# A change to a kernel

A Trainium2 kernel in raw Bass. Each change is traced through the code before it is run; then its result is given, and at the end why.

## The inputs

From the reference program:

~~~python
kernel_name = 'mk_xattn_ffn_d4_seqx_r8_1cff67'
~~~

The reference program's inputs, by name, type and shape:

~~~text
x: float32 [2, 256, 512]
ctx_4096: float32 [2, 512, 512]
mask_BxSxS2_ff0: float32 [2, 256, 512]
mask_SxS2_bk0: bool [256, 512]
L0_xattn_wq: float32 [512, 4096]
L0_xattn_wk: float32 [512, 1024]
L0_xattn_wv: float32 [512, 1024]
L0_xattn_wo: float32 [4096, 512]
L0_ffn_w12: float32 [1024, 512]
L0_ffn_b12: float32 [1024]
L0_ffn_w3: float32 [512, 512]
L0_ffn_b3: float32 [512]
L1_xattn_Wq: float32 [1536, 512]
L1_xattn_Wk: float32 [384, 512]
L1_xattn_Wv: float32 [384, 512]
L1_xattn_Wo: float32 [512, 1536]
L1_ffn_W_base: float32 [512, 512]
L1_ffn_b_base: float32 [512]
L1_ffn_W_router: float32 [8, 512]
L1_ffn_b_router: float32 [8]
L1_ffn_lora_A: float32 [8, 512, 16]
L1_ffn_lora_B: float32 [8, 16, 512]
L2_xattn_Wq: float32 [512, 4096]
L2_xattn_Wk: float32 [512, 512]
L2_xattn_Wv: float32 [512, 512]
L2_xattn_Wo: float32 [4096, 512]
L2_ffn_A: float32 [64, 16, 512]
L2_ffn_B: float32 [64, 512, 16]
L2_ffn_Wr: float32 [64, 512]
L3_xattn_w_q: float32 [512, 512]
L3_xattn_w_k: float32 [128, 512]
L3_xattn_w_v: float32 [128, 512]
L3_xattn_w_out: float32 [512, 512]
L3_ffn_W1: float32 [2048, 512]
L3_ffn_b1: float32 [2048]
L3_ffn_W2: float32 [512, 2048]
L3_ffn_b2: float32 [512]
~~~

## The kernel

This version passes the check below. Parts that the changes do not touch are left out, as marked.

~~~python
from contextlib import ExitStack
import numpy as np
import concourse.bass as bass
from concourse import mybir
ALU = mybir.AluOpType
ACT = mybir.ActivationFunctionType
AX = mybir.AxisListType
F32 = mybir.dt.float32
F32R = mybir.dt.float32r
BF16 = mybir.dt.bfloat16
U8 = mybir.dt.uint8
P = 128
B, SQ, SK, D = 2, 256, 512, 512
T = B * SQ
C = B * SK
DK = D // P
TT = T // P
HG = 4
# ... lines 19 to 23 left out
class Layer:
    def __init__(self, name, groups, hd, self_keys, kv_every, rope):
        self.name, self.groups, self.hd, self.kv_every, self.rope = name, groups, hd, kv_every, rope
        self.self_keys = self_keys
        self.keys = SK + (SQ if self_keys else 0)
        self.kt = self.keys // P
        self.parts = 3 if self_keys else 2
        self.early = 2
        self.kv_tiles = 3 * self.parts
# ... lines 33 to 38 stand in the diff
TILES = 2 * B * HG
UNITS = B * HG
PIPE = TILES + 4
def program(nc, A, out):
    ctx = ExitStack()
    with ctx:
# ... lines 45 to 49 left out
        def sem(name):
            return ctx.enter_context(nc.semaphore(name))
# ... lines 52 to 55 left out
        W = {"q": [at("wq_hi", [P, 4, 512], F32R, 64), at("wq_lo", [P, 4, 512], F32R, 72)],
             "o": [at("wo_hi", [P, 4, 512], F32R, 80), at("wo_lo", [P, 4, 512], F32R, 88)],
             "kv": [at("wkv_hi", [P, 4, 256], F32R, 96), at("wkv_lo", [P, 4, 256], F32R, 100)]}
        raw_big = at("raw_big", [P, 4, 512], F32, 104)
        raw_kv = at("raw_kv", [P, 4, 256], F32, 112)
        RAW = {"q": raw_big, "o": raw_big, "kv": raw_kv}
# ... lines 62 to 96 left out
        SP = {l.name: attention_space(l) for l in (L0, L1, L2)}
# ... lines 98 to 178 left out
        ps_o = ctx.enter_context(nc.psum_tensor("ps_o", [P, 512], F32))
        turn_banks = [ps_t[0], ps_t[1], ps_t[2], ps_o]
        ring = [ps_s[:, i, :] for i in range(4)]
        s_const = sem("const_in")
        s_x = sem("x_in")
# ... lines 184 to 189 stand in the diff
        s_rstd = sem("rstd_ready")
        s_xn = sem("xn_ready")
        w_in = {r: sem(f"w_{r}_in") for r in ("q", "kv", "o", "f")}
        w_rdy = {r: sem(f"w_{r}_split") for r in ("q", "kv", "o", "f")}
        g_full = sem("gemm_tile_full")
        g_hi = sem("gemm_tile_hi_out")
        g_free = sem("gemm_tile_out")
# ... lines 197 to 209 left out
        s_olo = sem("attention_out_lo")
# ... lines 211 to 215 left out
        class Start:
            def __init__(self, g, hi, tile, piece, unit, q, kv, o):
                self.g, self.hi, self.tile, self.piece, self.unit = g, hi, tile, piece, unit
                self.q, self.kv, self.o = q, kv, o
        counts = {n: 0 for n in ("g", "hi", "tile", "piece", "unit", "q", "kv", "o")}
        START = {}
        def phase(name, **adds):
            START[name] = Start(**counts)
            for k, v in adds.items():
                counts[k] += v
        def attention_counts(l):
# ... lines 227 to 233 stand in the diff
        phase("ln1", g=4, hi=4)
        phase("f0", g=8 + 4, hi=0, q=1, o=1)
        phase("ln2", g=4, hi=4)
        attention_counts(L1)
        phase("ln3", g=4, hi=4)
        phase("f1", g=4 + 4 + 1 + 4, hi=1, q=1, kv=1, o=1)
        phase("ln4", g=4, hi=4)
        attention_counts(L2)
        phase("ln5", g=4, hi=4)
        phase("f2", g=1 + 8 + 8 + 4, hi=8, q=2, kv=1, o=1)
        phase("ln6", g=4, hi=4)
        phase("l3", q=2, kv=2, o=2)
        phase("ln7", g=4, hi=4)
        phase("f3", q=4, o=4)
        def passes(pe, o, a, b, start, stop):
            pe.matmul(o, a[0], b[0], start=start, stop=False)
            pe.matmul(o, a[0], b[1], start=False, stop=False)
            return pe.matmul(o, a[1], b[0], start=False, stop=stop)
        def planes(t, *index):
            return [p[index] for p in t]
        def load(sp, role, n, src, before, parts=P, cols=512, tiles=4):
# ... lines 255 to 268 stand in the diff
        def split_all(pool, role, n, used, parts=P, cols=512):
            for piece in range(4):
                split(pool, role, n, used, piece, parts, cols)
        class Norm:
            def __init__(self, i):
                self.i, self.c = i, START[f"ln{i}"]
            def dve(self, e, link):
                if self.i:
                    e.wait_ge(g_free, self.c.g)
# ... lines 278 to 315 left out
            def act(self, e):
                if self.i == 0:
                    for d in range(DK):
                        e.wait_ge(s_xfull, d + 1)
                        e.activation(xT[0][:, d, :], turn_banks[d][:, :], ACT.Copy).then_inc(s_xhi, 1)
# ... lines 321 to 324 left out
        def split_context(e, b):
            for d in range(DK):
                e.wait_ge(s_chi, DK * b + d + 1)
# ... lines 328 to 332 left out
        def turn_pe(e, src, g, banks):
            for d in range(4):
                if g + d > 3:
                    e.wait_ge(g_free, g + d - 3)
# ... lines 337 to 339 left out
        def hi_act(e, dst, src, g, scale=1.0):
            e.wait_ge(g_full, g + 1)
            e.activation(dst, src, ACT.Copy, scale=scale).then_inc(g_hi, 1)
        def lo_dve(e, dst, hi, src, hin, scale=1.0):
            e.wait_ge(g_hi, hin + 1)
            if scale == 1.0:
                e.tensor_tensor(dst, src, hi.bitcast(F32), ALU.subtract).then_inc(g_free, 1)
                return
            e.scalar_tensor_tensor(out=dst, in0=src, scalar=scale, in1=hi.bitcast(F32),
                                   op0=ALU.mult, op1=ALU.subtract).then_inc(g_free, 1)
# ... lines 350 to 354 left out
                lo_dve(e, dst[1][:, d, :], dst[0][:, d, :], banks[d][:, :], hi + d)
        class Job:
            def __init__(self, n, kind, g, i, own, end):
                self.n, self.kind, self.g, self.i, self.own, self.end = n, kind, g, i, own, end
                self.width = SQ if own else 512
# ... lines 360 to 375 stand in the diff
            "l1": "k1@0 K1@2 V1@2 v1@4 o0@5 o1@7 o2@9 o3@10 o0@14 o1@16",
            "l2": "o0@1 o1@3 o2@6 o3@9 o0@13 o1@15",
        }
        class Attention:
            def __init__(self, l, A, first_before, free=None):
                self.free = free
                self.l, self.s, self.c = l, SP[l.name], START[l.name]
                self.wkv, self.wq, self.wo = A[l.name + "_wkv"], A[l.name + "_wq"], A[l.name + "_wo"]
                self.first_before = first_before
                self.kvs = l.groups // l.kv_every
                self.N = l.groups * TILES
                self.place()
            def place(self):
                l = self.l
                self.jobs, self.parts, self.ended, self.values = [], {}, {}, {}
                def job(name, g, slots):
                    kind, i = name[0].lower(), int(name[1])
                    j = Job(len(self.jobs), kind, g, i, name[0].isupper(), slots[-1])
                    self.jobs.append(j)
                    for part, k in enumerate(slots):
                        self.parts.setdefault(k, []).append((j, part))
                    self.ended.setdefault(j.end, []).append(j)
                    if kind == "v":
                        self.values.setdefault((j.end + 2) | 1, []).append(j)
                n = self.N
                def listed(text, g):
                    seen = set()
                    for item in text.split():
                        name, at = item.split("@")
                        kv = g // l.kv_every
# ... lines 406 to 419 stand in the diff
                    kv = g // l.kv_every
                    for m, name in enumerate(order):
                        own = {"q": g + 1, "o": g - 1}.get(name[0], kv + (name[1] == "0"))
                        if own < (l.groups if name[0] in "qo" else self.kvs):
# ... lines 424 to 431 stand in the diff
                    j.hi = i
                    j.rope = i if l.rope else None
                for i, j in enumerate(x for x in self.jobs if x.kind == "v"):
                    j.stage = i
                self.find = {(j.kind, j.g, j.i, j.own): j for j in self.jobs}
                self.piece, self.v_piece, p = {}, {}, 0
                for k in self.slots:
                    for j in self.values.get(k, ()):
                        self.v_piece[j.n] = p
                        p += 1
                    if 0 <= k - 2 < n:
# ... lines 443 to 449 stand in the diff
                return (ring[3], ps_t[2][:, :])[j.n % 2]
            def unit_at(self, k):
                return (k - 5) // 2 if k % 2 and 0 <= k - 5 < self.N else None
            def turned(self, tile):
# ... lines 454 to 456 left out
                    ps_s[:, :, :].rearrange("p a n -> p (a n)")[:, 768 * (k % 2):768 * (k % 2) + 768]
            def key_at(self, k, kk):
                if k % 2 == 0 or not self.l.self_keys:
                    return kk * P
# ... lines 461 to 474 stand in the diff
            def v_turned(self, j):
# ... lines 476 to 487 stand in the diff
                        load(e, "q", None, self.wq[g + 1], before, cols=HG * l.hd)
                        before = ("q", c.q + g + 2)
                    kv = g // l.kv_every
                    if g % l.kv_every == 0 and kv + 1 < self.kvs:
                        load(e, "kv", None, self.wkv[kv + 1], ("kv", c.kv + kv + 1), cols=2 * l.hd)
# ... lines 493 to 498 stand in the diff
            def pool_second(self, e):
                for piece in range(2, 4):
                    split(e, "q", self.c.q, None, piece, cols=HG * self.l.hd)
            def pool(self, e):
# ... lines 503 to 515 stand in the diff
                        for piece in range(4):
                            next_q(g, piece)
                        for piece in range(4):
                            next_kv(g, piece)
                        for piece in range(4):
                            own_o(g, piece)
                    return
                for k in self.slots:
                    for j in self.ended.get(k - 1, ()):
                        if j.rope is not None:
                            r = j.rope
                            e.wait_ge(g_free, self.full(j))
# ... lines 528 to 545 left out
            def pe(self, e, after_first=None):
                l, c, sp = self.l, self.c, self.s
                hd = l.hd
                def operand_ready(j):
                    if j.rope is not None:
                        e.wait_ge(s_qk, j.rope + 1)
                    else:
                        e.wait_ge(g_free, self.full(j))
                def project(j, part):
                    o = self.bank(j)
                    if j.n == 0 and c.g:
                        e.wait_ge(g_free, c.g - 3 + part)
                    elif part == 0 and j.n == 1:
                        e.wait_ge(s_xout, TT)
                        if c.g:
                            e.wait_ge(g_free, c.g)
                    elif part == 0 and j.n:
                        e.wait_ge(g_free, c.g + j.n - 1)
                    if j.kind == "o":
                        t, u0 = j.i, c.unit + j.g * UNITS
                        if part == 0 and t == 0:
# ... lines 567 to 580 stand in the diff
                            e.wait_ge(w_rdy["kv"], 8 * (c.kv + j.g + 1))
                            e.wait_ge(s_csplit[j.i], DK)
                        c0 = hd if j.kind == "v" else 0
# ... lines 584 to 597 stand in the diff
                            operand_ready(self.find["k", g // l.kv_every, b, True])
                    q = planes(self.q_planes(g), slice(0, hd), hh, slice(b * SQ + qt * P, b * SQ + (qt + 1) * P))
                    o = self.scores_out(k)
                    if k >= 2:
                        e.wait_ge(s_max if l.rope else s_exp, c.tile + k - 1)
                    at = self.key_at(k, 0)
                    mm = passes(e, o[:, at:at + SK], q, planes(sp.k, slice(0, hd), b, slice(0, SK)), True, True)
                    if l.self_keys:
# ... lines 606 to 608 left out
                        mm = passes(e, o[:, at:at + SQ], q, planes(sp.k, slice(0, hd), b, slice(SK, SK + SQ)), True, True)
# ... lines 610 to 622 left out
                def turn_values(j):
                    o = take_turn_bank(self.v_piece[j.n])
                    e.wait_ge(g_free, self.full(j))
# ... lines 626 to 628 left out
                def attend(u):
# ... lines 630 to 635 left out
                    if u >= 1:
                        e.wait_ge(s_olo, c.unit + u)
# ... lines 638 to 654 left out
            def act(self, e):
                l, c, sp = self.l, self.c, self.s
                hd = l.hd
                def turned_hi(k):
                    u, qt = k // 2, k % 2
                    if qt == 0 and u >= 2:
                        e.wait_ge(s_pv, c.unit + u - 1)
                    for m, (k0, nk) in enumerate(l.pieces):
                        p = self.piece[k, m]
                        e.wait_ge(s_T, c.piece + p + 1)
                        e.activation(sp.pt[u % 2][0][:, k0:k0 + nk, qt * P:(qt + 1) * P],
                                     ps_t[p % 2][:, 0:nk * P].rearrange("p (k q) -> p k q", q=P), ACT.Copy).then_inc(s_thi, 1)
                for k in self.slots:
                    if 0 <= k - 3 < self.N:
                        turned_hi(k - 3)
                    for j in self.ended.get(k - 1, ()):
                        if j.rope is not None:
                            e.wait_ge(g_full, self.full(j))
                            if j.rope >= 2:
                                e.wait_ge(s_ra, j.rope - 1)
                            for p0, p1 in ((0, 64), (64, 0)):
                                e.activation(sp.rb[p0:p0 + 64, j.rope % 2, :], self.bank(j)[p1:p1 + 64, :], ACT.Copy)\
                                    .then_inc(s_swap, 1)
                    if 0 <= k - 1 < self.N and k % 2:
                        e.wait_ge(s_rec, c.tile + k)
                        pr = sp.p[:, (k - 1) % 3, :]
                        e.activation(pr, pr, ACT.Copy, scale=rinv[:, (k - 1) % TILES:(k - 1) % TILES + 1]).then_inc(s_scl[0], 1)
# ... lines 682 to 688 stand in the diff
                        e.wait_ge(s_max, c.tile + k + 1)
                        e.activation(sp.p[:, k % 3, :], sp.p[:, k % 3, :] if l.rope else self.scores_out(k), ACT.Exp,
                                     bias=nmax[:, i:i + 1], scale=-1.0 if l.rope else 1.0,
                                     accum_out=rsum[:, i:i + 1]).then_inc(s_exp, 1)
                    for j in self.values.get(k, ()):
                        e.wait_ge(s_T, c.piece + self.v_piece[j.n] + 1)
                        e.activation(self.v_tile(j, 0), self.v_turned(j), ACT.Copy).then_inc(s_thi, 1)
                    for j in self.ended.get(k - 2, ()):
                        if j.rope is not None:
                            e.wait_ge(s_ra, j.rope + 1)
                            e.activation(self.qk_tile(j, 0), sp.ra[:, j.rope % 2, :], ACT.Copy,
                                         scale=l.scale if j.kind == "q" else 1.0).then_inc(g_hi, 1)
                    u = self.unit_at(k)
                    if u is not None:
                        e.wait_ge(s_pv, c.unit + u + 1)
                        e.activation(self.o_planes(u, hd)[0], ps_o[0:hd, 0:SQ], ACT.Copy).then_inc(s_ohi, 1)
            def dve(self, e, link):
                l, c, sp = self.l, self.c, self.s
                hd = l.hd
                def largest(k):
                    g, i = k // TILES, k % TILES
                    b, qt = i // (2 * HG), i % 2
# ... lines 711 to 719 left out
                def turned_lo(k):
                    u, qt = k // 2, k % 2
# ... lines 722 to 727 left out
                def operand_lo(j, src, done):
                    dst, hi = self.qk_tile(j, 1), self.qk_tile(j, 0)
                    e.wait_ge(g_hi, c.hi + j.hi + 1)
                    if j.kind == "k":
                        e.tensor_tensor(dst, src, hi.bitcast(F32), ALU.subtract).then_inc(done, 1)
                    else:
                        e.scalar_tensor_tensor(out=dst, in0=src, scalar=l.scale, in1=hi.bitcast(F32),
                                               op0=ALU.mult, op1=ALU.subtract).then_inc(done, 1)
                def rotate(j):
# ... lines 737 to 746 left out
                    e.tensor_tensor(ra_, v3(self.bank(j)), tab(sp.cos), ALU.mult).then_inc(g_free, 1)
                    e.tensor_tensor(rb_, rb_, tab(sp.sin), ALU.mult).then_inc(s_rot, 1)
                def project_out(j):
                    e.wait_ge(g_full, self.full(j))
                    if j.kind == "v":
# ... lines 752 to 754 left out
                        e.tensor_copy(xn[0:hd, j.stage % 4, 0:j.width], self.bank(j)[0:hd, 0:j.width]).then_inc(g_free, 1)
                        return
                    t = j.i
                    if j.g:
                        e.wait_ge(g_free, self.full(self.find["o", j.g - 1, t, False]))
                    e.tensor_tensor(x[:, t, :], self.bank(j), x[:, t, :], ALU.add).then_inc(g_free, 1)
                    if j.g == l.groups - 1 and t < TT - 1:
                        e.wait_ge(g_free, self.full(j))
                        e.bn_stats(st[:, t, :], x[:, t, :])
                for k in self.slots:
# ... lines 765 to 774 left out
                    for j in self.ended.get(k - 3, ()):
                        if j.rope is not None:
                            operand_lo(j, sp.ra[:, j.rope % 2, :], s_qk)
                    for j in self.ended.get(k - 1, ()):
                        if j.rope is not None:
                            rotate(j)
                    if 0 <= k - 3 < self.N:
                        turned_lo(k - 3)
                    for j in self.ended.get(k - 1, ()):
# ... lines 784 to 790 stand in the diff
                        e.wait_ge(s_thi, c.piece + self.v_piece[j.n] + 1)
                        e.tensor_tensor(self.v_tile(j, 1), self.v_turned(j), self.v_tile(j, 0).bitcast(F32),
                                        ALU.subtract).then_inc(s_tlo, 1)
                    u = self.unit_at(k)
                    if u is not None:
                        e.wait_ge(s_ohi, c.unit + u + 1)
                        ot = self.o_planes(u, hd)
                        e.tensor_tensor(ot[1], ps_o[0:hd, 0:SQ], ot[0].bitcast(F32), ALU.subtract).then_inc(s_olo, 1)
        def ring_of(n, c):
            return ring[(c.g + n) % 4]
        def turned(e, c, d, n=0):
            if n == 0:
                e.wait_ge(g_free, c.g - 3 + d)
        def take_bank(e, n, c):
            if c.g + n > 3:
                e.wait_ge(g_free, c.g + n - 3)
            return ring_of(n, c)
        def token_gemm(e, n, c, a, b, kts, width=512):
# ... lines 809 to 815 left out
        def add_to_x(e, n, c, last=False):
            for t in range(TT):
                e.wait_ge(g_full, c.g + n + t + 1)
                e.tensor_tensor(x[:, t, :], ring_of(n + t, c), x[:, t, :], ALU.add).then_inc(g_free, 1)
                if last and t < TT - 1:
                    e.wait_ge(g_free, c.g + n + t + 1)
# ... lines 822 to 829 left out
        s_f0e, s_f0s, s_f0hi, s_f0lo = (sem(f"f0_{n}") for n in ("exp", "bias_negated", "hi", "lo"))
# ... lines 831 to 843 left out
        def f0_pe(e):
            for j in range(4):
                for role in ("q", "o"):
                    e.wait_ge(w_rdy[role], 8 * ((c0.q if role == "q" else c0.o) + 1))
# ... lines 848 to 854 left out
            e.wait_ge(w_rdy["f"], 8)
# ... lines 856 to 864 left out
        def f0_act(e):
            for j in range(4):
                e.wait_ge(g_full, c0.g + 2 * j + 1)
                e.wait_ge(s_f0s, 1)
                if j >= 2:
                    e.wait_ge(g_free, c0.g + 2 * j - 3)
                e.activation(f0_e[:, j % 2, :], ring_of(2 * j, c0), ACT.Exp, bias=f0_nb[:, j:j + 1],
                             scale=-1.0).then_inc(s_f0e, 1)
                e.wait_ge(g_free, c0.g + 2 * j + 2)
                e.activation(f_h[0][:, j, :], f0_g[:, :], ACT.Copy).then_inc(s_f0hi, 1)
        def f0_dve(e, link):
            e.wait_ge(s_lay, LAY["f0"])
            e.tensor_scalar(f0_nb[:, :], f0_b12[:, :], -1.0, None, ALU.mult).then_inc(s_f0s, 1)
            for j in range(4):
# ... lines 879 to 881 left out
                e.scalar_tensor_tensor(out=f0_s[:, :], in0=ring_of(2 * j, c0), scalar=f0_b12[:, j:j + 1],
                                       in1=f0_e[:, j % 2, :], op0=ALU.add, op1=ALU.mult).then_inc(g_free, 1)
                e.wait_ge(g_full, c0.g + 2 * j + 2)
                e.wait_ge(g_free, c0.g + 2 * j + 1)
                e.scalar_tensor_tensor(out=f0_g[:, :], in0=ring_of(2 * j + 1, c0), scalar=f0_b12[:, 4 + j:5 + j],
                                       in1=f0_s[:, :], op0=ALU.add, op1=ALU.mult).then_inc(g_free, 1)
# ... lines 888 to 891 left out
            for t in range(TT):
                e.wait_ge(g_full, c0.g + 8 + t + 1)
                e.tensor_tensor(x[:, t, :], turn_banks[t][:, :], x[:, t, :], ALU.add).then_inc(g_free, 1)
                if t < TT - 1:
                    e.wait_ge(g_free, c0.g + 8 + t + 1)
                    e.bn_stats(st[:, t, :], x[:, t, :])
        c1 = START["f1"]
# ... lines 899 to 904 stand in the diff
            load(e, "o", c1.o, A["f1_lb"], ("q", c1.q + 1), cols=128)
        def f1_pool_first(e):
            split_all(e, "kv", c1.kv, c1.g - 8, cols=256)
            split_all(e, "q", c1.q, c1.g - 8)
        def f1_pool(e):
            split_all(e, "o", c1.o, c1.g - 4, cols=128)
        s_f1h = sem("f1_experts_weighted")
        def f1_pe(e):
            e.wait_ge(w_rdy["kv"], 8 * (c1.kv + 1))
            token_gemm(e, 0, c1, xT_of, lambda k: planes(W["kv"], slice(None), k, slice(0, 256)), range(DK), 256)
            e.wait_ge(w_rdy["q"], 8 * (c1.q + 1))
# ... lines 916 to 921 left out
            e.wait_ge(g_free, c1.g + 9)
            e.wait_ge(w_rdy["o"], 8 * (c1.o + 1))
# ... lines 924 to 930 left out
        def f1_dve(e, link):
            e.wait_ge(s_lay, LAY["f1"])
            for t in range(TT):
                e.wait_ge(g_full, c1.g + t + 1)
                e.tensor_tensor(f1_z[:, t, :], ring_of(t, c1)[:, 128:136], f1_br[:, :], ALU.add)
                e.tensor_copy(f1_h[:, t, :], ring_of(t, c1)[:, 0:128]).then_inc(g_free, 1)
            e.wait_ge(g_free, c1.g + 4)
# ... lines 938 to 973 left out
        def f2_pe(e):
            e.wait_ge(w_rdy["kv"], 8 * (c2.kv + 1))
# ... lines 976 to 985 left out
            for half, role in enumerate(("q", "o")):
                e.wait_ge(w_rdy[role], 8 * ((c2.q, c2.o)[half] + 1))
                token_gemm(e, 1 + 4 * half, c2, xT_of, lambda k: planes(W[role], slice(None), k, slice(None)), range(DK))
            for half in range(2):
                e.wait_ge(g_free, c2.g + 5 + 4 * half)
                turn_pe(e, f2_tok[:, half, :, :], c2.g + 9 + 4 * half, banks_at(c2.g + 9 + 4 * half))
            e.wait_ge(w_rdy["f"], 8 * 2)
            e.wait_ge(w_rdy["q"], 8 * (c2.q + 2))
            for t in range(TT):
                o = take_bank(e, 17 + t, c2)
                for k in range(8):
                    if t == 0:
                        e.wait_ge(g_free, c2.g + 9 + k + 1)
# ... lines 999 to 1007 left out
        def f2_dve(e, link):
# ... lines 1009 to 1011 left out
            e.tensor_copy(f2_s[:, :, :].rearrange("p t k -> p (t k)"), ring_of(0, c2)[:, 0:256]).then_inc(g_free, 1)
            e.wait_ge(g_free, c2.g + 1)
# ... lines 1014 to 1029 left out
            for half in range(2):
                for t in range(TT):
                    n = 1 + 4 * half + t
                    e.wait_ge(g_full, c2.g + n + 1)
                    e.tensor_tensor(f2_tok[:, half, t, :].rearrange("p (k r) -> p k r", r=16),
                                    ring_of(n, c2).rearrange("p (k r) -> p k r", r=16),
                                    f2_g[:, t, 32 * half:32 * half + 32].unsqueeze(2).to_broadcast([P, 32, 16]),
                                    ALU.mult).then_inc(g_free, 1)
# ... lines 1038 to 1041 left out
        s3 = {n: sem(f"l3_{n}") for n in ("S", "max", "exp", "rec", "T", "thi", "tlo", "pv", "spread", "scaled", "ohi", "olo", "zero", "sel",
                                         "job_full", "job_hi", "job_out")}
        N3 = 4 * 32
        class Job3:
# ... lines 1046 to 1048 left out
            def bank(self):
                if self.n < 4 or self.n == 5:
                    return ring[self.n % 4 if self.n < 4 else 0]
                return ring[0] if self.n == L3_JOBS - 1 else ps_t[2][:, :]
        def l3_plan():
            jobs = []
            def job(kind, blk, i, *slots):
                jobs.append(Job3(len(jobs), kind, blk, i, slots))
# ... lines 1057 to 1111 left out
        def l3_sp(e):
            e.wait_ge(w_rdy["kv"], 8 * c3.kv)
            e.dma_start(raw_kv[:, :, 0:192], A["l3_wkv"][0]).then_inc(w_in["kv"], 16)
            e.dma_start(raw_kv[:, :, 192:256], A["l3_wkv"][1][:, :, 128:192]).then_inc(w_in["kv"], 16)
# ... lines 1116 to 1119 left out
            e.wait_ge(w_rdy["kv"], 8 * (c3.kv + 1))
            e.dma_start(raw_kv[:, :, 0:128], A["l3_wkv"][1][:, :, 0:128]).then_inc(w_in["kv"], 16)
# ... lines 1122 to 1124 left out
        def l3_split_kv(e, which, cols):
            e.wait_ge(w_in["kv"], 16 * c3.kv + (32 if which == 0 else 48))
            for piece in range(4):
                w = raw_kv[:, piece, 0:cols]
                hi, lo = W["kv"][0][:, piece, 0:cols], W["kv"][1][:, piece, 0:cols]
                e.tensor_tensor(hi, w, one[:, 0:1].to_broadcast([P, cols]), ALU.mult).then_inc(w_rdy["kv"], 1)
                e.wait_ge(w_rdy["kv"], 8 * (c3.kv + which) + 2 * piece + 1)
                e.tensor_tensor(lo, w, hi.bitcast(F32), ALU.subtract).then_inc(w_rdy["kv"], 1)
# ... lines 1133 to 1137 left out
        def l3_pool(e):
            split_all(e, "q", c3.q, c3.g - 4)
            for k in slots3:
# ... lines 1141 to 1179 left out
                if k % 8 == 5 and 0 <= k - 13 < N3:
# ... lines 1181 to 1183 left out
                    hi, lo = [a[:, m, b * SQ:(b + 1) * SQ] for a in l3ot]
# ... lines 1185 to 1187 left out
                    e.tensor_tensor(hi, l3o[:, u % 2, :], one[:, 0:1].to_broadcast([P, SQ]), ALU.mult).then_inc(s3["ohi"], 1)
                    e.wait_ge(s3["ohi"], u + 1)
                    e.tensor_tensor(lo, l3o[:, u % 2, :], hi.bitcast(F32), ALU.subtract).then_inc(s3["olo"], 1)
        def l3_project(e, j, part):
            if part == 0 and j.n >= 4:
                e.wait_ge(s3["job_out"], {4: 0, 5: 1, L3_JOBS - 1: j.n - 1}.get(j.n, j.n) or 1)
            o = j.bank()
            if j.kind == "o":
                if part == 0:
                    e.wait_ge(w_rdy["o"], 8 * (c3.o + j.blk // 2 + 1))
# ... lines 1198 to 1201 left out
            elif j.kind == "q":
                b = j.blk % 2
                if part == 0:
                    e.wait_ge(w_rdy["q"], 8 * (c3.q + j.blk // 2 + 1))
# ... lines 1206 to 1209 left out
            else:
                b = j.blk % 2
                if part == 0:
                    e.wait_ge(w_rdy["kv"], 8 * (c3.kv + 1 + (j.kind == "k" and j.blk >= 2)))
# ... lines 1214 to 1218 left out
        def l3_pe_first(e):
            for j in jobs3[0:2]:
                for part in range(4):
                    if part == 0:
                        last = c3.g - 8
                        e.wait_ge(g_free, last + (j.n - last) % 4 + 1)
                    l3_project(e, j, part)
        def l3_pe(e):
# ... lines 1227 to 1233 left out
            def scores(quad, qt):
# ... lines 1235 to 1237 left out
                if quad:
                    e.wait_ge(s3["max"], 4 * quad - 2 + 2 * qt)
# ... lines 1240 to 1294 left out
        def l3_act(e):
            def job_out(j):
                e.wait_ge(s3["job_full"], j.n + 1)
                if j.kind == "k":
                    if j.blk >= 2:
                        e.wait_ge(s3["S"], 32 * (j.blk - 1))
                    e.activation(l3y[j.blk % 2][0][:, :], j.bank(), ACT.Copy).then_inc(s3["job_hi"], 1)
                elif j.kind == "q":
                    if j.hi >= 2:
                        e.wait_ge(s3["job_out"], jobs3[j.n - 2].n + 1)
                    e.activation(l3t[:, j.hi % 2, :], j.bank()[:, 0:SQ], ACT.Copy, scale=l3selq[:, 0:1]).then_inc(s3["job_hi"], 1)
# ... lines 1306 to 1308 left out
            for k in slots3:
                if k % 32 == 5 and 0 <= k < N3:
# ... lines 1311 to 1315 left out
                    e.activation(l3v[blk % 2][:, :, :].rearrange("p t (g c) -> p t g c", c=160)[:, :, :, 0:16],
                                 ps_t[p % 2][:, 0:256].rearrange("p (t g d) -> p t g d", t=4, d=16), ACT.Copy).then_inc(s3["thi"], 1)
                if k % 8 == 3 and 0 <= k - 11 < N3:
# ... lines 1319 to 1323 left out
                    e.activation(l3r[:, u % 2, :], ps_t[p % 2][:, 0:SQ], ACT.Copy).then_inc(s3["thi"], 1)
# ... lines 1325 to 1339 left out
                if 0 <= k - 3 < N3:
                    i = k - 3
                    p, u, qt = piece_at3["t", i], l3_unit(i), l3_tile(i)[3]
# ... lines 1343 to 1345 left out
                    e.activation(l3pt[u % 2][0][:, :, qt * P:(qt + 1) * P],
                                 ps_t[p % 2][:, :].rearrange("p (k q) -> p k q", q=P), ACT.Copy).then_inc(s3["thi"], 1)
# ... lines 1348 to 1356 left out
        def l3_dve(e, link):
            def job_out(j):
                if j.kind == "k":
                    e.wait_ge(s3["job_hi"], j.hi + 1)
                    y = l3y[j.blk % 2]
                    e.tensor_tensor(y[1][:, :], j.bank(), y[0][:, :].bitcast(F32), ALU.subtract).then_inc(s3["job_out"], 1)
# ... lines 1363 to 1367 left out
                elif j.kind == "v":
                    e.wait_ge(s3["job_full"], j.n + 1)
                    e.tensor_copy(l3vs[:, j.blk, :], j.bank()).then_inc(s3["job_out"], 1)
                else:
# ... lines 1372 to 1375 left out
                    e.tensor_tensor(x[:, t, :], j.bank(), x[:, t, :], ALU.add).then_inc(s3["job_out"], 1)
# ... lines 1377 to 1379 left out
            def largest(i):
                _, _, _, qt = l3_tile(i)
# ... lines 1382 to 1392 left out
            for k in slots3:
# ... lines 1394 to 1401 left out
                if 0 <= k - 3 < N3:
                    i = k - 3
                    p, qt = piece_at3["t", i], l3_tile(i)[3]
# ... lines 1405 to 1415 left out
                if k % 8 == 4 and 0 <= k - 12 < N3:
# ... lines 1417 to 1421 left out
                    e.tensor_tensor(l3o[:, u % 2, :], ps_o[:, 0:SQ], l3r[:, u % 2, :], ALU.mult).then_inc(s3["scaled"], 1)
# ... lines 1423 to 1450 left out
        def f3_sp(e):
            def load_chunk(cc):
                src = A["f3_w1"][cc] if cc < 4 else A["f3_w2"][cc - 4]
                e.dma_start(raw_of(cc)[:, :, :], src).then_inc(w_in["qo"[cc % 2]], 16)
# ... lines 1455 to 1462 left out
            e.wait_ge(w_rdy["o"], 8 * cf.o)
# ... lines 1464 to 1466 left out
            e.wait_ge(w_rdy["q"], 8 * (cf.q + 1))
# ... lines 1468 to 1473 left out
            e.wait_ge(w_rdy["o"], 8 * (cf.o + 1))
# ... lines 1475 to 1477 left out
            for cc in range(4, 8):
                role = "qo"[cc % 2]
                e.wait_ge(w_rdy[role], 8 * ((cf.q, cf.o)[cc % 2] + cc // 2))
# ... lines 1481 to 1485 left out
        def f3_split(e, cc, piece):
            role = "qo"[cc % 2]
            n = (cf.q, cf.o)[cc % 2] + cc // 2
            if piece == 0:
                e.wait_ge(w_in[role], 16 * n + 16)
            w = raw_of(cc)[:, piece, :]
            hi, lo = W[role][0][:, piece, :], W[role][1][:, piece, :]
            e.tensor_tensor(hi, w, one[:, 0:1].to_broadcast([P, 512]), ALU.mult).then_inc(w_rdy[role], 1)
            e.wait_ge(w_rdy[role], 8 * n + 2 * piece + 1)
            e.tensor_tensor(lo, w, hi.bitcast(F32), ALU.subtract).then_inc(w_rdy[role], 1)
        def f3_pool(e):
            for cc in range(1, 8):
# ... lines 1498 to 1501 left out
                else:
                    e.wait_ge(s4["used"], 4 * (cc - 5))
# ... lines 1504 to 1524 left out
        def rows_out(e, r, part, o, sig):
            src = o.bitcast(BF16).rearrange("p (k w) -> p k w", k=2 if r >= 4 else 8)
            dst = q_w1[:, 2 * part:2 * part + 2, (r - 4) * 512:(r - 3) * 512] if r >= 4 else \
                q_w2[:, 8 * part:8 * part + 8, r * P:(r + 1) * P]
            e.activation(dst, src, ACT.Copy).then_inc(sig, 1)
# ... lines 1530 to 1532 left out
        def f3_norm_act(e):
            def hi(d):
                e.wait_ge(s4["x_mask"], 2 * d + 2)
                e.activation(xT[0][:, d, :], xF[:, d, :], ACT.Copy, scale=q_mo[:, d:d + 1]).then_inc(g_hi, 1)
# ... lines 1537 to 1542 left out
        def f3_norm_dve(e, link):
            def lo(d):
# ... lines 1545 to 1555 left out
        def f3_pe(e):
            def rows(r):
# ... lines 1558 to 1571 left out
            def out_first(j):
                chunk, role = j // 4, "qo"[(j // 4) % 2]
# ... lines 1574 to 1594 left out
            def out_second(hb):
                cc, role = 4 + hb // 4, "qo"[(hb // 4) % 2]
# ... lines 1597 to 1808 left out
        a1 = Attention(L1, A, ("o", START["l1"].o), {"q": START["f0"].g + 8, "kv": START["f0"].g})
# ... lines 1810 to 1936 left out
def _layout(i):
# ... lines 1938 to 1940 left out
    def groups(w, n):
# ... lines 1942 to 1944 left out
    def rows(b):
# ... lines 1946 to 1976 left out
    wq = i["L3_xattn_w_q"].reshape(2, 4, 4, 16, 512).transpose(0, 2, 1, 3, 4)
    wq = np.stack([wq, wq], 3).reshape(1024, 512)
# ... lines 1979 to 1982 left out
    wo = i["L3_xattn_w_out"].T.reshape(2, 4, 4, 16, 512).transpose(0, 2, 1, 3, 4)
    a["l3_wo"] = np.stack([wo, wo], 3).reshape(2, 4, 128, 512).transpose(0, 2, 1, 3)
    a["l3_mask"] = i["mask_SxS2_bk0"].reshape(2, 128, 512).transpose(1, 0, 2)
    lo = (np.arange(128) % 32 >= 16).astype(np.float32)
# ... lines 1987 to 1994 left out
def kernel(**inputs):
# ... lines 1996 to 2002 left out
    A = {k[3:]: nc.dram_tensor(k, v.shape, _mybir.dt.from_np(v.dtype), kind="ExternalInput").ap() for k, v in arrays.items()}
# ... lines 2004 to 2007 left out
~~~

## The check

Each version is built for the chip and then run in the instruction-level simulator with its race detector on. The run must end, and the outputs must be finite and agree with the reference within bounds. A version can fail by a data race, a semaphore race, a deadlock, NaN or inf, wrong values, a read of memory that it has not written, or a refusal by the build. The simulator fills memory that was never written with NaN and refuses most reads of bytes that still belong to an earlier tile. The race detector takes semaphore waits and drains, with what follows from them, as order. Queue order serves between TensorE's matmuls and transposes, except in the row-tile case below; on another engine it does not order a compute instruction's write after an earlier compute instruction's read, whatever the distance. It also counts as data races, when nothing orders them, two engines on one PSUM bank and 32-partition quadrant, reads included; two matmuls from different row tiles of one tiling mode into one bank and quadrant; and two Pool instructions in which different Q7 cores both read or both write the same 16 partitions, the cores being counted from each operand's start partition. A wait on an engine's compute instruction covers its earlier compute instructions. Most reads of SBUF or PSUM bytes last written under another tensor's name are refused, padding included.

## Change 1, to the kernel above

~~~diff
--- before.py
+++ after.py
@@ -33,6 +33,9 @@
         self.kv_hi = 2 * self.parts
         self.pieces = [(0, 4), (4, 2)] if self_keys else [(0, 4)]
         self.scale = float(hd) ** -0.5
+        self.packed = hd == 96
+        self.qt = 3 if self.packed else HG
+        self.rows = P if self.packed else hd
 L0 = Layer("l0", 8, 128, False, 1, True)
 L1 = Layer("l1", 4, 96, True, 1, False)
 L2 = Layer("l2", 8, 128, True, 2, False)
@@ -184,6 +187,9 @@
         s_ctx = [sem("first_context_in"), sem("second_context_in")]
         s_lay = sem("layer_consts_in")
         s_csplit = [sem("first_context_split"), sem("second_context_split")]
+        s_pq, s_po = sem("packed_q_weights_in"), sem("packed_o_weights_in")
+        s_qmove = sem("fourth_query_head_assembled")
+        s_omove = [sem("first_batch_fourth_head_spread"), sem("second_batch_fourth_head_spread")]
         s_xfull, s_xhi, s_xout = sem("first_x_turned"), sem("first_x_hi_out"), sem("first_x_out")
         s_chi = sem("context_hi")
         s_ve = sem("var_eps_ready")
@@ -227,7 +233,7 @@
             n = l.groups
             kv = n // l.kv_every
             parts = B * (2 if l.self_keys else 1)
-            phase(l.name, g=8 * n + 2 * kv * parts, hi=4 * n + kv * parts, tile=n * TILES,
+            phase(l.name, g=(HG + l.qt) * n + 2 * kv * parts, hi=l.qt * n + kv * parts, tile=n * TILES,
                   piece=n * TILES * len(l.pieces) + kv * parts, unit=n * UNITS, q=n, kv=kv, o=n)
         phase("ln0")
         attention_counts(L0)
@@ -255,14 +261,24 @@
             if before is not None:
                 sp.wait_ge(w_rdy[before[0]], before[1] * 8)
             sp.dma_start(RAW[role][0:parts, 0:tiles, 0:cols], src).then_inc(w_in[role], 16)
-        def split(pool, role, n, used, piece, parts=P, cols=512):
+        def load_packed_q(sp, src, before):
+            sp.wait_ge(w_rdy[before[0]], before[1] * 8)
+            to = raw_big[:, :, 0:384].rearrange("p d (t c) -> p d t c", c=P)
+            for t in range(3):
+                sp.dma_start(to[:, :, t, 0:96], src[:, :, t * 96:(t + 1) * 96]).then_inc(s_pq, 16)
+                sp.dma_start(to[:, :, t, 96:P], src[:, :, 288 + 32 * t:320 + 32 * t])\
+                    .then_inc(w_in["q"] if t == 2 else s_pq, 16)
+        def load_packed_o(sp, src, before):
+            sp.wait_ge(w_rdy[before[0]], before[1] * 8)
+            sp.dma_start(raw_big[0:96, 0:3, :], src[:, 0:3, :]).then_inc(s_po, 16)
+            sp.dma_start(raw_big[96:P, 0:3, :], src[:, 3, :].rearrange("(t p) c -> p t c", t=3)).then_inc(w_in["o"], 16)
+        def split(pool, role, n, used, piece, parts=P, cols=512, flat=False):
             if piece == 0:
                 pool.wait_ge(w_in[role], n * 16 + 16)
                 if used is not None:
                     pool.wait_ge(g_full, used)
-            w = RAW[role][0:parts, piece, 0:cols]
-            hi = W[role][0][0:parts, piece, 0:cols]
-            lo = W[role][1][0:parts, piece, 0:cols]
+            w, hi, lo = (a[:, :, :].rearrange("p a n -> p (a n)")[:, piece * cols:(piece + 1) * cols] if flat else
+                         a[0:parts, piece, 0:cols] for a in (RAW[role], *W[role]))
             pool.tensor_tensor(hi, w, one[0:parts, 0:1].to_broadcast([parts, cols]), ALU.mult).then_inc(w_rdy[role], 1)
             pool.wait_ge(w_rdy[role], n * 8 + (2 * piece + 1))
             pool.tensor_tensor(lo, w, hi.bitcast(F32), ALU.subtract).then_inc(w_rdy[role], 1)
@@ -360,16 +376,18 @@
                 self.hi = self.rope = self.stage = None
         ORDER = {
             "l0": ["k1 o0 o1 v1 o2 o3 q0 k0 q1 v0 q2 q3"],
-            "l1": ["k1 K1 o0 v1 V1 o1 o2 o3 q0 k0 K0 q1 v0 V0 q2 q3"],
             "l2": ["k1 K1 o0 v1 V1 o1 o2 o3 q0 q1 q2 q3", "o0 o1 o2 o3 q0 q1 k0 K0 q2 v0 V0 q3"],
         }
         FIRST = {
             "l0": "k0@-6 v0@-5 q0@-4 q1@-3 q2@-2 q3@-1 k1@0 v1@2,3,3,4 "
                   "q0@8 k0@9,9,10,10 q1@10,10,11,11 v0@12 q2@13,13,14,14 q3@14,14,15,15",
-            "l1": "q0@-4 k0@-3 K0@-2 q1@-1 v0@0 V0@1 q2@2 q3@3 k1@4 K1@5 v1@6 V1@7 "
-                  "q0@8 k0@9 K0@10 q1@11 v0@12 V0@13 q2@14 q3@15",
+            "l1": "q0@-4 k0@-3 K0@-2 q1@-1 q2@0 v0@1 V0@1 k1@3 K1@4 v1@6 V1@7 "
+                  "q0@8 K0@9 q1@10 V0@11 q2@12 k0@13,13,14,14 v0@14,14,15,15",
             "l2": "q0@-4 k0@-3 K0@-2 q1@-1 v0@0 V0@1 q2@2 q3@3 k1@4 K1@5 v1@6 V1@7 "
                   "q0@8 q1@10 q2@12 q3@14",
+        }
+        MIDDLE = {
+            "l1": "k1@0 K1@1 o0@2 o1@3 v1@4 V1@5 o2@6 o3@7 q0@8 K0@9 q1@10 V0@11 q2@12 k0@13,13,14,14 v0@14,14,15,15",
         }
         LAST = {
             "l0": "k1@0 o0@2 o1@4 v1@5 o2@7 o3@9 o0@14,14,15,15 o1@16,16,17,17",
@@ -406,14 +424,20 @@
                         if g == 0:
                             own = {"q": 0, "o": None}.get(name[0], kv) if name not in seen else \
                                 {"q": 1}.get(name[0], kv + 1)
+                        elif g < l.groups - 1:
+                            own = {"q": g + 1, "o": g - 1}.get(name[0], kv + (name[1] == "0"))
                         else:
                             own = {"o": g - 1 if name not in seen else g}.get(name[0], kv)
                         seen.add(name)
                         at = [int(a) for a in at.split(",")]
-                        job(name, own, [g * TILES + a for a in (at * 4 if len(at) == 1 else at)])
+                        at = at * (l.qt if name[0] == "o" else DK) if len(at) == 1 else at
+                        job(name, own, [g * TILES + a for a in at])
                 self.begin = int(FIRST[l.name].split()[0].split("@")[1])
                 listed(FIRST[l.name], 0)
                 for g in range(1, l.groups - 1):
+                    if l.name in MIDDLE:
+                        listed(MIDDLE[l.name], g)
+                        continue
                     order = ORDER[l.name][g % l.kv_every].split()
                     even = 4
                     pair = len(order) * 8 // TILES
@@ -424,8 +448,9 @@
                             job(name, own, [g * TILES + (4 * m + part) // pair * 2 + ((4 * m + part) % pair >= even)
                                             for part in range(4)])
                 listed(LAST[l.name], l.groups - 1)
-                job("o2", l.groups - 1, [n + 2, n + 2, n + 2, n + 4])
-                job("o3", l.groups - 1, [n + 2, n + 2, n + 2, n + 4])
+                end = [n + 3, n + 3, n + 4] if l.packed else [n + 2, n + 2, n + 2, n + 4]
+                job("o2", l.groups - 1, end)
+                job("o3", l.groups - 1, end)
                 self.slots = range(self.begin, n + 7)
                 his = [j for j in self.jobs if j.kind in "qk"]
                 for i, j in enumerate(his):
@@ -443,7 +468,7 @@
                         for m in range(len(l.pieces)):
                             self.piece[k - 2, m] = p
                             p += 1
-                assert len(self.jobs) == 8 * l.groups + 2 * self.kvs * B * (2 if l.self_keys else 1)
+                assert len(self.jobs) == (HG + l.qt) * l.groups + 2 * self.kvs * B * (2 if l.self_keys else 1)
             def full(self, j):
                 return self.c.g + j.n + 1
             def bank(self, j):
@@ -461,14 +486,18 @@
                 return kk * P + SQ if kk < 4 else (kk - 4) * P
             def q_planes(self, g):
                 return self.s.q[g % 2]
+            def head(self, u):
+                return (0, 1, 3, 2)[u % HG] if self.l.packed else u % HG
             def o_planes(self, u, hd):
-                hh, b = u % HG, u // HG % B
+                hh, b = self.head(u), u // HG % B
                 return [a[0:hd, hh, b * SQ:(b + 1) * SQ] for a in self.s.q[u // UNITS % 2]]
             def qk_tile(self, j, plane):
                 hd, sp = self.l.hd, self.s
                 if j.kind == "q":
-                    return sp.q[j.g % 2][plane][0:hd, j.i, :]
+                    return sp.q[j.g % 2][plane][0:self.l.rows, j.i, :]
                 return sp.k[plane][0:hd, j.i, SK:SK + SQ] if j.own else sp.k[plane][0:hd, j.i, 0:SK]
+            def qk_bank(self, j):
+                return self.bank(j)[0:self.l.rows if j.kind == "q" else self.l.hd, 0:j.width]
             def v_tile(self, j, plane):
                 lo, hi = (4, 6) if j.own else (0, 4)
                 return self.s.v[plane][:, j.i, lo:hi, 0:self.l.hd]
@@ -476,12 +505,44 @@
                 return ps_t[self.v_piece[j.n] % 2][:, 0:j.width].rearrange("p (t d) -> p t d", d=P)[:, :, 0:self.l.hd]
             def raw_before(self, g):
                 return ("q", self.c.q + 1) if g == 0 else ("o", self.c.o + g)
+            def move_queries(self, e, g):
+                q = self.s.q[g % 2]
+                for t in range(3):
+                    e.wait_ge(g_free, self.full(self.find["q", g, t, False]))
+                    for a in q:
+                        e.dma_start(a[32 * t:32 * t + 32, 3, :].bitcast(F32), a[96:P, t, :].bitcast(F32)).then_inc(s_qmove, 16)
+            def move_out(self, e, g, b):
+                cols = slice(b * SQ, (b + 1) * SQ)
+                e.wait_ge(s_qmove, 96 * (g + 1))
+                e.wait_ge(s_olo, self.c.unit + g * UNITS + b * HG + 3)
+                for a in self.s.q[g % 2]:
+                    for t in range(3):
+                        e.dma_start(a[96:P, t, cols].bitcast(F32), a[32 * t:32 * t + 32, 3, cols].bitcast(F32)).then_inc(s_omove[b], 16)
+            def sp_packed(self, e):
+                l, c = self.l, self.c
+                for g in range(l.groups):
+                    if g + 1 < l.groups:
+                        load_packed_q(e, self.wq[g + 1], self.raw_before(g))
+                        load(e, "kv", None, self.wkv[g + 1], ("kv", c.kv + g + 1), cols=2 * l.hd)
+                    self.move_queries(e, g)
+                    if g:
+                        self.move_out(e, g - 1, 1)
+                    load_packed_o(e, self.wo[g], ("q", c.q + min(g + 2, l.groups)))
+                    self.move_out(e, g, 0)
+            def sp_last(self, e):
+                self.move_out(e, self.l.groups - 1, 1)
             def sp_first(self, e):
                 l, c = self.l, self.c
-                load(e, "q", c.q, self.wq[0], self.first_before, cols=HG * l.hd)
+                if l.packed:
+                    load_packed_q(e, self.wq[0], self.first_before)
+                else:
+                    load(e, "q", c.q, self.wq[0], self.first_before, cols=HG * l.hd)
                 load(e, "kv", c.kv, self.wkv[0], ("kv", c.kv) if c.kv else None, cols=2 * l.hd)
             def sp(self, e):
                 l, c = self.l, self.c
+                if l.packed:
+                    self.sp_packed(e)
+                    return
                 for g in range(l.groups):
                     before = self.raw_before(g)
                     if g + 1 < l.groups:
@@ -493,6 +554,8 @@
                     load(e, "o", None, self.wo[g], before, parts=l.hd)
             def pool_first(self, e):
                 l, c = self.l, self.c
+                if l.packed:
+                    e.wait_ge(s_pq, 80)
                 split_all(e, "kv", c.kv, self.free["kv"], cols=2 * l.hd)
                 for piece in range(2):
                     split(e, "q", c.q, self.free["q"], piece, cols=HG * l.hd)
@@ -503,13 +566,20 @@
                 l, c, sp = self.l, self.c, self.s
                 def next_q(g, piece):
                     if g + 1 < l.groups:
-                        split(e, "q", c.q + g + 1, self.full(self.find["q", g, 3, False]), piece, cols=HG * l.hd)
+                        if l.packed and piece == 0:
+                            e.wait_ge(s_pq, 80 * (g + 2))
+                        split(e, "q", c.q + g + 1, self.full(self.find["q", g, l.qt - 1, False]), piece, cols=HG * l.hd)
                 def next_kv(g, piece):
                     kv = g // l.kv_every
                     if g % l.kv_every == 0 and kv + 1 < self.kvs:
                         split(e, "kv", c.kv + kv + 1, self.full(self.find["v", kv, 1, l.self_keys]), piece, cols=2 * l.hd)
                 def own_o(g, piece):
                     used = self.full(self.find["o", g - 1, 3, False]) if g else c.g or None
+                    if l.packed:
+                        if piece == 0:
+                            e.wait_ge(s_po, 16 * (g + 1))
+                        split(e, "o", c.o + g, used, piece, cols=384, flat=True)
+                        return
                     split(e, "o", c.o + g, used, piece, parts=l.hd)
                 if not l.rope:
                     for g in range(l.groups):
@@ -567,14 +637,16 @@
                             e.wait_ge(w_rdy["o"], 8 * (c.o + j.g + 1))
                         if part == 0 and t < 2:
                             e.wait_ge(s_olo, u0 + HG)
-                        if t >= 2:
-                            e.wait_ge(s_olo, u0 + HG + part + 1)
-                        mm = passes(e, o, planes(self.q_planes(j.g), slice(0, hd), part, slice(t * P, (t + 1) * P)),
-                                    planes(W["o"], slice(0, hd), part, slice(None)), part == 0, part == HG - 1)
+                        if t >= 2 and (part == 2 or not l.packed):
+                            e.wait_ge(s_olo, u0 + HG + (HG if l.packed else part + 1))
+                        if part == 0 and l.packed:
+                            e.wait_ge(s_omove[t // 2], 96 * (j.g + 1))
+                        mm = passes(e, o, planes(self.q_planes(j.g), slice(0, l.rows), part, slice(t * P, (t + 1) * P)),
+                                    planes(W["o"], slice(0, l.rows), part, slice(None)), part == 0, part == l.qt - 1)
                     elif j.kind == "q":
                         if part == 0 and j.i == 0:
                             e.wait_ge(w_rdy["q"], 8 * (c.q + j.g + 1))
-                        mm = passes(e, o[0:hd, :], planes(W["q"], slice(None), part, slice(j.i * hd, (j.i + 1) * hd)),
+                        mm = passes(e, o[0:l.rows, :], planes(W["q"], slice(None), part, slice(j.i * l.rows, (j.i + 1) * l.rows)),
                                     planes(xT, slice(None), part, slice(0, T)), part == 0, part == DK - 1)
                     else:
                         if part == 0:
@@ -584,14 +656,17 @@
                         src, lo = (xT, j.i * SQ) if j.own else (cT, j.i * SK)
                         mm = passes(e, o[0:hd, 0:j.width], planes(W["kv"], slice(None), part, slice(c0, c0 + hd)),
                                     planes(src, slice(None), part, slice(lo, lo + j.width)), part == 0, part == DK - 1)
-                    if part == 3:
+                    if part == (l.qt if j.kind == "o" else DK) - 1:
                         mm.then_inc(g_full, 1)
                 def scores(k):
                     g, i = k // TILES, k % TILES
                     u, qt = i // 2, i % 2
-                    b, hh = u // HG, u % HG
+                    b, hh = u // HG, self.head(u)
                     if b == 0 and qt == 0:
-                        operand_ready(self.find["q", g, hh, False])
+                        if hh < l.qt:
+                            operand_ready(self.find["q", g, hh, False])
+                        else:
+                            e.wait_ge(s_qmove, 96 * (g + 1))
                     if i % 8 == 0 and g % l.kv_every == 0:
                         operand_ready(self.find["k", g // l.kv_every, b, False])
                         if l.self_keys:
@@ -682,7 +757,7 @@
                     for j in self.ended.get(k - 1, ()):
                         if j.rope is None and j.kind in "qk":
                             e.wait_ge(g_full, self.full(j))
-                            e.activation(self.qk_tile(j, 0), self.bank(j)[0:hd, 0:j.width], ACT.Copy,
+                            e.activation(self.qk_tile(j, 0), self.qk_bank(j), ACT.Copy,
                                          scale=l.scale if j.kind == "q" else 1.0).then_inc(g_hi, 1)
                     if 0 <= k < self.N:
                         i = k % TILES
@@ -784,7 +859,7 @@
                         if j.rope is not None:
                             continue
                         if j.kind in "qk":
-                            operand_lo(j, self.bank(j)[0:hd, 0:j.width], g_free)
+                            operand_lo(j, self.qk_bank(j), g_free)
                         else:
                             project_out(j)
                     for j in self.values.get(k, ()):
@@ -899,6 +974,7 @@
         def f1_sp(e):
             load(e, "kv", c1.kv, A["f1_wa"], ("kv", c1.kv), cols=256)
             load(e, "q", c1.q, A["f1_wb"], ("o", c1.o))
+            a1.sp_last(e)
             e.wait_ge(g_full, c1.g - 4)
             e.dma_start(f_rowb[:, :], A["f1_bb"]).then_inc(s_lay, 16)
             e.dma_start(f1_br[:, :], A["f1_br"]).then_inc(s_lay, 16)
~~~

### Trace

1. The diff, hunk by hunk.
- Layer: `packed` when hd is 96 (only L1), with qt=3 and rows=128.
- New semaphores: s_pq, s_po, s_qmove, s_omove[2].
- `attention_counts`: per group, g is 4+qt jobs and hi is qt.
- `load_packed_q`, `load_packed_o`: DMAs into raw_big. `split` gains `flat`.
- FIRST and MIDDLE for l1 rewritten; `listed` serves middle groups; o jobs have 3 parts; the tail slots change.
- `head`, `qk_tile`, `qk_bank`: unit order 0,1,3,2 and 128-row query tiles.
- `move_queries`, `move_out`, `sp_packed`, `sp_last`: SBUF-to-SBUF DMAs on sp.q, and a new SP order.
- Pool: s_pq and s_po waits, flat o splits.
- PE: o waits on s_omove, scores wait on s_qmove.
- ACT and DVE use `qk_bank`; f1_sp calls `a1.sp_last`.

2. Counts. L1 has 4 groups and kv_every 1. Jobs are (4+3)*4 + 2*4*2*2 = 60, which is what the assert and the `g=` phase give (28+32). FIRST lists group 0 in full and group 1's q0..q2, k0, K0, v0, V0. MIDDLE for g=1,2 takes `{"q": g + 1, "o": g - 1}`, and index-0 k/v take kv+1. LAST takes o of group 2, then o of group 3. The counts close.

3. Packed layout. `load_packed_q` puts 96 columns of head t and 32 columns of head 3 (288+32t) into tile t, covering all of 0:384. Five DMAs add 80 to s_pq and the sixth adds 16 to w_in["q"]. `load_packed_o` fills raw_big[:, 0:3, :], 1536 elements per partition; the flat split does 4 pieces of 384, so tiles 0..2 are covered before the PE reads parts 0..2. Every byte read is written, and the row order of Q tiles and Wo tiles agrees.

4. Fourth head. Does scores read slot 3 before it is assembled? `move_queries` waits g_free for each q tile, then 6 DMAs add 96; scores with hh=3 wait `s_qmove, 96 * (g + 1)`. That is the third unit of group g, because `head` gives (0,1,3,2). `move_out(g,b)` waits s_olo for 3 units of batch b, exactly head 3's output, and s_qmove before overwriting rows 96:128. PE o jobs wait s_omove[t//2] at 96*(g+1) and s_olo for units 0, 1 and 3. Closed.

5. Reuse of sp.q[g%2] by group g+2. Could `move_queries(g+2)` write slot 3 while `move_out(g)` still reads it? The queue is not relied on here to order DMAs. The q jobs of g+2 sit at slots 8, 10, 12 of group g+1, after o0@2..o3@7 of group g on the PE, and these waited on both s_omove semaphores. SP then waits g_free of those q jobs. Ordered.

6. Deadlock. The SP order for group g is load q(g+1), load kv(g+1), move_queries(g), move_out(g-1,1), load o(g), move_out(g,0). move_out(g-1,1) needs a unit around slot 16g+1; load o(g) follows, and the PE needs those weights only from slot 16(g+1)+2. own_o(g) waits for o3(g-1) at 16g+7. move_out(g,0) needs a unit around 16g+9; load q(g+2) follows for q0 at 16(g+1)+8. `sp_last` follows loads that need only own_o(3). No cycle.

7. raw_big as a shared buffer, group by group. Each load must wait until Pool has split what raw_big held.
- g=0: q(1) waits ("q", c.q+1); o(0) waits ("q", c.q+2), the split of q(1). Good.
- g=1: q(2) waits ("o", c.o+1); o(1) waits ("q", c.q+3). Good.
- g=2: q(3) waits ("o", c.o+2); o(2) waits ("q", c.q+4). Good.
- g=3: there is no q load. `load_packed_o(e, self.wo[g], ("q", c.q + min(g + 2, l.groups)))` again waits ("q", c.q+4), which was already met before o(2) was loaded. raw_big now holds o(2), and the split that must finish is own_o(2), w_rdy["o"] at 8*(c.o+3). The old code took `before = self.raw_before(g)` here, ("o", c.o+3); that wait has gone.

8. Does another wait on SP cover own_o(2)? Between the two loads SP runs move_out(2,0), move_queries(3) and move_out(2,1).
- move_queries(3) waits g_free of q(3). Its weights come from next_q(2), which precedes own_o(2) on Pool, so it does not cover it.
- move_out(2,0) and move_out(2,1) wait s_qmove at 288 and s_olo, the latter up to unit+16+4+3, whose last unit is index 22, around slot 2*22+5 = 49.
- PE meets `w_rdy["o"]` at 8*(c.o+3) only in o0 of group 2, which LAST puts at slot 48+5 = 53. The k/v jobs before that need kv splits, which precede own_o(2).
- Pool in L1 does only next_q, next_kv, own_o and then returns, so no softmax step passes through it. After own_o(2) Pool's next work is own_o(3), because next_q(3) and next_kv(3) do nothing.

So no wait reaches SP from own_o(2). The DMA writes for o(3) into raw_big[0:96, 0:3, :] and [96:128, 0:3, :] are unordered with Pool's reads of o(2), and with the o(2) DMA writes as well.

9. Does elapsed time save it? own_o(2) can start around slot 39 and o(3) is loaded around slot 49, so the values may come out right. Between Pool's reads and SP's DMA writes the detector counts only waits and drains and what follows from them, so the pair is a race on any schedule.

10. A companion effect: Pool's waits `s_po, 16*(g+1)` and w_in["o"] for g=2 are not ordered before o(3)'s increments, so a semaphore complaint is possible too. The memory access comes first: the o(3) DMA writes its bytes before its completion increment lands.

11. Remaining places. s_pq: load q(g+2) waits own_o(g), which on Pool follows the s_pq wait of next_q(g); closed. s_omove: move_out(3,0) needs a unit around slot 57, while o0(2) at 53 has already waited; closed. Query tiles of 128 rows use the full PSUM bank and `rows` on the activation and subtraction; legal. f1_sp's q load waits ("o", c1.o), so o(3) is split first; closed.

12. Forecast: the certain fault is the last group's wo load, which waits on a q split already passed and overwrites raw_big with no order after Pool's split of group 2's wo. A data race is expected, with a semaphore race as the nearest alternative.

Verdict before the run: it fails with a data race (chance of passing: 5 in 100).

### Result

The version failed with a data race.

~~~text
RaceCondition: Single-core race (core 0)
WRITE(raw_big_61) without proper synchronization with prior op READ(raw_big_61) which is Pool instruction #360, but this WRITE is only synchronized with Pool instructions through #358. The current op is SDMA packets on HWDGE queue of SP (qSPDynamicHW) engines 0,1,2,3,4,5,6,7,8,9,10,11,12,13,14,15 (#130 on engine 0).
Prior Instruction I-1236 :  PL TensorTensor wait:S[w_o_split]>=89 out=[dt.float32r@wo_lo_58_set:[[2048, 128], [1, 384]]] in=[dt.float32@raw_big_61_set:[[2048, 128], [1, 384]], dt.float32@wo_hi_57_set:[[2048, 128], [1, 384]]] op=AluOpType.subtract  update:S[w_o_split]++1
Current Instruction I-408 :  SP DMACopy wait:S[w_q_split]>=104 out=[dt.float32@raw_big_61_set:[[2048, 96], [1, 1536]]] in=[dt.float32@in_l1_wo_set+589824:[[2048, 96], [1, 1536]]] queue=qSPDynamicHW mode=Copy oob_is_err=True cce_op=AluOpType.bypass single_packet=False ant_dge_precooked=True  update:S[packed_o_weights_in]+=16
~~~

## Trying a fix

Step 7 of the trace found this. SP `I-408` carries `w_q_split>=104`, the wait ("q", c.q+4), and reads `in_l1_wo_set+589824`, the last group's wo. Pool `I-1236`, waiting on `w_o_split>=89`, is the first low split of group 2's wo. A repair needs ("o", c.o+3), 96.

~~~diff
--- before.py
+++ after.py
@@ -528,5 +528,5 @@
                     if g:
                         self.move_out(e, g - 1, 1)
-                    load_packed_o(e, self.wo[g], ("q", c.q + min(g + 2, l.groups)))
+                    load_packed_o(e, self.wo[g], ("q", c.q + g + 2) if g + 1 < l.groups else self.raw_before(g))
                     self.move_out(e, g, 0)
             def sp_last(self, e):
~~~

For the last group `raw_before(g)` gives ("o", c.o+3), so SP waits for all eight splits of group 2's wo before either packed wo DMA. That orders Pool's reads and its load waits too. Those splits need o(2), already loaded, and the finished o3 of group 1, so no cycle is added. Groups 0 to 2 keep their waits, and no count or space changes. The remaining risk is a fault that the first one hid, in the later moves or the tail. Chance of passing: 87 in 100.

The patched version passed the check.

The pass confirms that the restored `w_rdy["o"]` wait removes the reported race and exposes no second one in the simulator; the patched version was not run on a chip. The patch cures the fault. It gives up only the overlap of the last packed wo load with Pool's split of group 2's wo, which was never safe. The packed layout and groups 0 to 2 stay as they were, and the printed lines show no other place to mend.

## Why change 1 failed

Waits and drains order; a threshold already met by an earlier wait of the same engine orders nothing new. That is the checker's rule. The old `before = self.raw_before(g)` protected this load.

A chip is exposed too: the Trainium skill (DMA: Bandwidth & Descriptors) says a semaphore wait happens on the issuing sequencer, and the engines only drain queues. Nothing would hold the DMA back if Pool lagged, and o(3) could be split in place of o(2).

The trace in hindsight. The forecast was right, and steps 7 and 8 decided it.

Step 4 is inexact in "s_olo for units 0, 1 and 3": the printed waits are `u0 + HG` for t < 2 and, at part 2 for t >= 2, `u0 + HG + HG`, that is, all four units of the batch. Before part 2 of a batch 1 job, of these two waits only the one on s_omove stands; `move_out` gives it after s_olo has reached the first three units of that batch, so heads 0 and 1 are covered.

Step 2 is false in "FIRST lists group 0 in full": group 0's o jobs are not in FIRST, and MIDDLE lists them at g=1 through `"o": g - 1`. The total of 60 stands.

Step 6's slots 16g+7 and 16(g+1)+2 fail for the groups that LAST places: o0 of group 2 is at slot 53, o3 of group 2 at 58 and o0 of group 3 at 62. `own_o(3)` still waits for a job that comes before o0 of group 3, so the conclusion stands.

Step 10's semaphore complaint did not come first; in the patched version the restored split wait follows Pool's s_po and w_in["o"] waits, so that doubt is absent there. The patched version also supports the closings in steps 4, 5, 6 and 11, for the simulator only.

To carry over. When a staging buffer is shared by two alternating loads and the last trip drops one of them, check that the other load's wait names the split of what the buffer then holds, or that some other wait orders the load after that split; a clamp such as `min(g + 2, l.groups)` can repeat a threshold already met.
